# A change to a kernel

A Trainium2 kernel in Tile for eight cores. Each change is traced through the code before it is run; then its result is given, and at the end why.

## The inputs

From the reference program:

~~~python
kernel_name = 'mk_adaln_ffn_d1_seqx_r4_fa0594'
~~~

The reference program's inputs, by name, type and shape, before any split over the cores:

~~~text
x: bfloat16 [32, 64, 1024]
cond_128: bfloat16 [32, 128]
L0_cond_W0: bfloat16 [128, 128]
L0_cond_b0: bfloat16 [128]
L0_cond_W1: bfloat16 [128, 128]
L0_cond_b1: bfloat16 [128]
L0_cond_W2: bfloat16 [128, 8]
L0_cond_b2: bfloat16 [8]
L0_cond_weight: bfloat16 [8, 64, 64, 1]
L0_cond_bias_k: bfloat16 [8, 64]
L0_ffn_W_base: bfloat16 [1024, 1024]
L0_ffn_gate_W: bfloat16 [8, 1024]
L0_ffn_A: bfloat16 [8, 8, 1024]
L0_ffn_B: bfloat16 [8, 1024, 8]
~~~

## The kernel

This version passes the check below.

~~~python
from concourse import mybir
from concourse import bass
from concourse.replica_groups import get_dma_mask_from_physical
from concourse.libnrt import PhysicalAddress
from concourse.replica_groups import logical_to_physical_core_id
BF = mybir.dt.bfloat16
F32 = mybir.dt.float32
U32 = mybir.dt.uint32
AF = mybir.ActivationFunctionType
ALU = mybir.AluOpType
AX = mybir.AxisListType
ET = mybir.EngineType
N_ARMS = 128
def input_shard_spec():
    eight = ("core_a", "core_b", "hbm")
    return {"x": (eight, None, None), "cond_128": (eight, None)}
def kernel(tc, ins, outs):
    nc = tc.nc
    out = outs[0]
    x_in = ins["x"]
    W_in = ins["L0_ffn_W_base"]
    ps_space = bass.MemoryType.PSUM
    with (
        tc.tile_pool(name="sb", bufs=1) as sb,
        tc.tile_pool(name="tp", bufs=2, space=ps_space) as ps_tp,
        tc.tile_pool(name="xt", bufs=2, space=ps_space) as ps_xt,
        tc.tile_pool(name="sm", bufs=2, space=ps_space) as ps_sm,
        tc.tile_pool(name="op", bufs=2, space=ps_space) as ps_op,
    ):
        def T_(shape, dt, name):
            return sb.tile(shape, dt, name=name, tag=name)
        pieces = [(t, c0, 256) for c0 in range(0, 1024, 256) for t in range(2)]
        NP = len(pieces)
        mine = [T_([128, w], BF, f"mine{j}") for j, (_, _, w) in enumerate(pieces)]
        recv = [T_([128, 7, w], BF, f"recv{j}") for j, (_, _, w) in enumerate(pieces)]
        embT = T_([128, 4], BF, "embT")
        W0 = T_([128, 128], BF, "W0")
        W1 = T_([128, 128], BF, "W1")
        W2 = T_([128, 8], BF, "W2")
        rows = T_([1, 264], BF, "rows")
        wt = T_([128, 4, 64], BF, "wt")
        bk2 = T_([8, 2, 64], BF, "bk2")
        xs = T_([128, 2, 1024], BF, "xs")
        Gn = T_([128, 1024], BF, "Gn")
        Bn = T_([128, 8, 64], BF, "Bn")
        Bl = T_([128, 8, 8, 8], BF, "Bl")
        wq = [T_([128, 1024], BF, f"wq{j}") for j in range(8)]
        ident = T_([128, 128], BF, "ident")
        ones = T_([128, 128], BF, "ones")
        iota8 = T_([128, 8], U32, "iota8")
        hs = T_([128, 2, 128], BF, "hs")
        BD = T_([128, 2, 128], BF, "BD")
        Db = T_([128, 2, 128], BF, "Db")
        Bt = T_([128, 1024], BF, "Bt")
        xv = x_in[:, :, :].rearrange("(t b) i d -> (b i) t d", t=2)
        def dch(ap2d):
            return ap2d.rearrange("p (m c) -> p c m", c=8)
        with tc.manual_schedule(engines={ET.PE, ET.DVE, ET.Activation, ET.SP, ET.Pool}):
            nc.scalar.preload_act_table(AF.Gelu)
            nc.vector.memset(ident[:], 1.0)
            nc.vector.memset(ones[:], 1.0)
            with nc.allow_non_contiguous_dma(reason="small transposed loads"):
                nc.sync.dma_start(out=embT[:], in_=ins["cond_128"][:, :].rearrange("b e -> e b"))
                nc.sync.dma_start(out=W0[:], in_=ins["L0_cond_W0"][:, :])
                nc.sync.dma_start(out=rows[:, 0:128], in_=ins["L0_cond_b0"][:].rearrange("(o k) -> o k", o=1))
                nc.sync.dma_start(out=W1[:], in_=ins["L0_cond_W1"][:, :])
                nc.sync.dma_start(out=rows[:, 128:256], in_=ins["L0_cond_b1"][:].rearrange("(o k) -> o k", o=1))
                nc.sync.dma_start(out=rows[:, 256:264], in_=ins["L0_cond_b2"][:].rearrange("(o k) -> o k", o=1))
                nc.sync.dma_start(out=wt[:], in_=ins["L0_cond_weight"][:, :, :, :].rearrange("(t k) o i u -> (k o) t (i u)", t=4))
                nc.sync.dma_start(out=Gn[8:72, :], in_=ins["L0_ffn_A"][:, :, :].rearrange("e r d -> (e r) d"))
                nc.sync.dma_start(out=xs[:, 0, :], in_=xv[:, 0])
                nc.sync.dma_start(out=wq[0][:], in_=W_in[0:128, :])
                nc.sync.dma_start(out=Bl[:].rearrange("p e l r -> p e (l r)"), in_=ins["L0_ffn_B"][:, :, :].rearrange("e (p l) r -> p e (l r)", l=8))
                nc.sync.dma_start(out=xs[:, 1, :], in_=xv[:, 1])
                for j in range(1, 8):
                    nc.sync.dma_start(out=wq[j][:], in_=W_in[128 * j:128 * j + 128, :])
                nc.gpsimd.dma_start(out=W2[:], in_=ins["L0_cond_W2"][:, :])
                nc.gpsimd.affine_select(out=ident[:], in_=ident[:], compare_op=ALU.is_equal, fill=0.0, base=0, pattern=[[-1, 128]], channel_multiplier=1)
                nc.gpsimd.dma_start(out=Gn[0:8, :], in_=ins["L0_ffn_gate_W"][:, :])
                bsrc = ins["L0_cond_bias_k"][:, :]
                for u in range(2):
                    nc.gpsimd.dma_start(out=bk2[:, u, :], in_=bsrc)
            nc.gpsimd.iota(iota8[:], pattern=[[1, 8]], base=0, channel_multiplier=0, allow_small_or_imprecise_dtypes=True)
            nc.gpsimd.memset(BD[:], 0.0)
            nc.gpsimd.memset(hs[:, :, 64:128], 0.0)
            nc.vector.memset(Bt[64:128, :], 0.0)
            warm = ps_op.tile([128, 512], F32, name="warm", tag="op")
            def warm_up(k, n=4):
                for _ in range(k):
                    nc.tensor.matmul(warm[:, 0:128 * n].rearrange("p (a b) -> p a b", a=n), ones[:], ones[:].unsqueeze(1).to_broadcast([128, n, 128]), start=True, stop=True)
            h1 = T_([128, 4], BF, "h1")
            h2 = T_([128, 4], BF, "h2")
            warm_up(4)
            p1 = ps_sm.tile([128, 4], F32, name="p1", tag="sm")
            nc.tensor.matmul(p1[:], W0[:], embT[:], start=True, stop=False)
            nc.tensor.matmul(p1[:], rows[:, 0:128], ones[0:1, 0:4], start=False, stop=True)
            warm_up(2)
            nc.scalar.activation(h1[:], p1[:], AF.Gelu)
            p2 = ps_sm.tile([128, 4], F32, name="p2", tag="sm")
            nc.tensor.matmul(p2[:], W1[:], h1[:], start=True, stop=False)
            nc.tensor.matmul(p2[:], rows[:, 128:256], ones[0:1, 0:4], start=False, stop=True)
            warm_up(2)
            nc.scalar.activation(h2[:], p2[:], AF.Gelu)
            W2s = T_([128, 8], BF, "W2s")
            b2s = T_([1, 8], BF, "b2s")
            nc.vector.tensor_scalar(W2s[:], W2[:], -0.5, None, ALU.mult)
            nc.vector.tensor_scalar(b2s[:], rows[:, 256:264], -0.5, None, ALU.mult)
            lp = ps_sm.tile([128, 2, 8], F32, name="lp", tag="sm")
            nc.tensor.matmul(lp[:], ones[0:1, :], b2s[:].unsqueeze(1).to_broadcast([1, 2, 8]), start=True, stop=False)
            for b in range(2):
                for t in range(2):
                    nc.tensor.matmul(lp[64 * b:64 * b + 64, t, :], h2[:, 2 * t + b:2 * t + b + 1].to_broadcast([128, 64]), W2s[:], start=False, stop=(t == 1))
            mn = T_([128, 2], F32, "mn")
            th = T_([128, 2, 8], F32, "th")
            rd = T_([128, 2, 8], F32, "rd")
            ex = T_([128, 2, 8], BF, "ex")
            zs = T_([128, 2], F32, "zs")
            rz = T_([128, 2], F32, "rz")
            nc.vector.tensor_reduce(mn[:], lp[:], AX.X, ALU.min)
            for t in range(2):
                nc.scalar.activation(th[:, t, :], lp[:, t, :], AF.Tanh, bias=mn[:, t:t + 1], scale=-1.0)
            wkb = T_([128, 64, 8], BF, "wkb")
            bkT = T_([128, 8], F32, "bkT")
            wkp = ps_tp.tile([128, 4, 128], BF, name="wkp", tag="tp")
            for t in range(4):
                for b in range(2):
                    nc.tensor.transpose(wkp[64 * b:64 * b + 64, t, :], wt[:, t, :], ident[:])
            nc.scalar.copy(wkb[:].rearrange("p o (t k) -> p t k o", t=4), wkp[:].rearrange("p t (k o) -> p t k o", k=2))
            nc.vector.tensor_scalar(rd[:], th[:], -1.0, 1.0, ALU.mult, ALU.add)
            nc.vector.reciprocal(rd[:], rd[:])
            for t in range(2):
                nc.vector.scalar_tensor_tensor(ex[:, t, :], th[:, t, :], 1.0, rd[:, t, :], ALU.add, ALU.mult, accum_out=zs[:, t:t + 1])
            prod = T_([128, 2, 64, 8], BF, "prod")
            a1 = T_([128, 2, 64], BF, "a1")
            ag = T_([128, 2], F32, "ag")
            agj = T_([128, 2, 8], F32, "agj")
            def conv_w(eng, t):
                p = prod[:, t]
                eng.tensor_tensor(p, wkb[:], ex[:, t, :].unsqueeze(1).to_broadcast([128, 64, 8]), ALU.mult)
                if t == 0:
                    nc.vector.reciprocal(rz[:], zs[:])
                eng.tensor_tensor(p[:, :, 0:4], p[:, :, 0:4], p[:, :, 4:8], ALU.add)
                eng.tensor_tensor(p[:, :, 0:2], p[:, :, 0:2], p[:, :, 2:4], ALU.add)
                eng.tensor_tensor(a1[:, t], p[:, :, 0], p[:, :, 1], ALU.add)
                for b in range(2):
                    sl = slice(64 * b, 64 * b + 64)
                    eng.tensor_scalar(BD[sl, t, sl], a1[sl, t, :], rz[sl, t:t + 1], None, ALU.mult)
            def conv_b(t):
                nc.vector.scalar_tensor_tensor(agj[:, t, :], bkT[:], 1.0, ex[:, t, :], ALU.mult, ALU.mult, accum_out=ag[:, t:t + 1])
                nc.vector.tensor_scalar(Db[:, t, :], ident[:], ag[:, t:t + 1], rz[:, t:t + 1], ALU.mult, ALU.mult)
            GT = T_([128, 8, 72], BF, "GT")
            xnT = T_([128, 8, 128], BF, "xnT")
            XG = T_([128, 2, 72], BF, "XG")
            xT = T_([128, 2, 8, 128], BF, "xT")
            hsT = T_([128, 2, 128], BF, "hsT")
            WT = [T_([128, 8, 256], BF, f"WT{j}") for j in range(4)]
            ops = {}
            dv, ac = nc.vector.tensor_copy, nc.scalar.copy
            def conv(t, copies):
                for g in range(2):
                    xp = ps_xt.tile([128, 4, 128], F32, name="xp", tag="xp")
                    for c in range(4):
                        nc.tensor.matmul(xp[:, c, :], dch(xs[:, t])[:, 4 * g + c], BD[:, t, :], start=(c == 0), stop=False)
                    nc.tensor.matmul(xp[:], ones[:], Db[:, t, :].unsqueeze(1).to_broadcast([128, 4, 128]), start=False, stop=True)
                    copies[g](xT[:, t, 4 * g:4 * g + 4, :], xp[:])
            def gate(t, lg):
                m8 = T_([128, 8], F32, f"m8{t}")
                ix = T_([128, 8], U32, f"ix{t}")
                nb = T_([128, 1], F32, f"nb{t}")
                tg = T_([128, 8], F32, f"tg{t}")
                eq = T_([128, 2, 8], F32, f"eq{t}")
                mk = T_([128, 8], F32, f"mk{t}")
                wd = T_([128, 8], F32, f"wd{t}")
                nc.vector.max(m8[:], lg[:, 0:8])
                nc.vector.tensor_scalar(nb[:], m8[:, 0:1], m8[:, 1:2], -0.5, ALU.add, ALU.mult)
                nc.vector.max_index(ix[:], m8[:], lg[:, 0:8])
                nc.scalar.activation(tg[:], lg[:, 0:8], AF.Tanh, bias=nb[:])
                nc.vector.tensor_tensor(eq[:], iota8[:].unsqueeze(1).to_broadcast([128, 2, 8]), ix[:, 0:2].unsqueeze(2).to_broadcast([128, 2, 8]), ALU.is_equal)
                nc.vector.tensor_tensor(mk[:], eq[:, 0], eq[:, 1], ALU.add)
                nc.vector.scalar_tensor_tensor(wd[:], tg[:], 1.0, mk[:], ALU.add, ALU.mult)
                nc.vector.tensor_tensor(
                    hs[:, t, 0:64].rearrange("p (e r) -> p e r", e=8),
                    lg[:, 8:72].rearrange("p (e r) -> p e r", e=8),
                    wd[:].unsqueeze(2).to_broadcast([128, 8, 8]),
                    ALU.mult,
                )
            def gate_T(t):
                hp = ps_sm.tile([128, 128], BF, name="hp", tag="sm")
                nc.tensor.transpose(hp[:], hs[:, t, :], ident[:])
                nc.vector.tensor_copy(hsT[:, t, :], hp[:])
            def w_mm(j):
                wp = ps_tp.tile([128, 8, 128], BF, name="wp", tag="tp")
                for c in range(8):
                    nc.tensor.transpose(wp[:, c, :], dch(wq[j][:])[:, c], ident[:])
                return wp
            def w_out(j, wp, copy):
                copy(WT[j // 2][:, :, 128 * (j % 2):128 * (j % 2) + 128], wp[:])
            def main(j):
                t, c0, w = pieces[j]
                op = ps_op.tile([128, 512], F32, name="op", tag="op")
                ops[j] = op
                for c in range(8):
                    nc.tensor.matmul(op[:, 0:w], xT[:, t, c, :], WT[c0 // 256][:, c, :], start=(c == 0), stop=False)
            def finish(j):
                t, c0, w = pieces[j]
                nc.tensor.matmul(ops[j][:, 0:w], hsT[:, t, :], Bt[:, c0:c0 + w], start=False, stop=True)
                nc.vector.tensor_tensor(mine[j][:], ops[j][:, 0:w], xs[:, t, c0:c0 + w], ALU.add)
            conv_w(nc.vector, 0)
            conv_w(nc.gpsimd, 1)
            gp = ps_tp.tile([128, 8, 72], BF, name="gp", tag="tp")
            for c in range(8):
                nc.tensor.transpose(gp[:, c, :], dch(Gn[0:72, :])[:, c], ident[0:72, 0:72])
            ac(GT[:], gp[:])
            xq = ps_tp.tile([128, 8, 128], BF, name="xq", tag="tp")
            for c in range(8):
                nc.tensor.transpose(xq[:, c, :], dch(xs[:, 0])[:, c], ident[:])
            ac(xnT[:], xq[:])
            bkp = ps_sm.tile([128, 8], F32, name="bkp", tag="sm")
            nc.tensor.matmul(bkp[:], bk2[:].rearrange("k u o -> k (u o)"), ident[0:8, 0:8], start=True, stop=True)
            dv(bkT[:], bkp[:])
            conv_b(0)
            xg = ps_sm.tile([128, 2, 72], F32, name="xg", tag="sm")
            for c in range(8):
                nc.tensor.matmul(xg[:, 1, :], ones[:], GT[:, c, :], start=(c == 0), stop=(c == 7))
            w0 = w_mm(0)
            for c in range(8):
                nc.tensor.matmul(xg[:, 0, :], xnT[:, c, :], GT[:, c, :], start=(c == 0), stop=(c == 7))
            w_out(0, w0, ac)
            dv(XG[:], xg[:])
            conv(0, [ac, ac])
            lg0 = ps_sm.tile([128, 72], F32, name="lg", tag="sm")
            nc.tensor.matmul(lg0[:], BD[:, 0, :], XG[:, 0, :], start=True, stop=False)
            nc.tensor.matmul(lg0[:], Db[:, 0, :], XG[:, 1, :], start=False, stop=True)
            dv(Bn[:].rearrange("p l (e r) -> p l e r", e=8), Bl[:].rearrange("p e l r -> p l e r"))
            gate(0, lg0)
            bp = ps_tp.tile([64, 8, 128], BF, name="bp", tag="tp")
            for l in range(8):
                nc.tensor.transpose(bp[:, l, :], Bn[:, l], ident[:])
            ac(Bt[0:64, :].rearrange("p (o l) -> p l o", l=8), bp[:])
            w1 = w_mm(1)
            w_out(1, w1, ac)
            conv_b(1)
            gate_T(0)
            conv(1, [dv, ac])
            main(0)
            finish(0)
            lg1 = ps_sm.tile([128, 72], F32, name="lg", tag="sm")
            for c in range(8):
                nc.tensor.matmul(lg1[:], xT[:, 1, c, :], GT[:, c, :], start=(c == 0), stop=(c == 7))
            main(1)
            gate(1, lg1)
            w2 = w_mm(2)
            w_out(2, w2, ac)
            w3 = w_mm(3)
            w_out(3, w3, ac)
            gate_T(1)
            finish(1)
            main(2)
            finish(2)
            w4 = w_mm(4)
            w_out(4, w4, ac)
            main(3)
            finish(3)
            w5 = w_mm(5)
            w_out(5, w5, dv)
            w6 = w_mm(6)
            w_out(6, w6, ac)
            main(4)
            finish(4)
            w7 = w_mm(7)
            w_out(7, w7, ac)
            main(5)
            finish(5)
            main(6)
            finish(6)
            main(7)
            finish(7)
        ov = out[:, :, :].flatten().rearrange("(r t p c) -> r t p c", r=8, t=2, p=128)
        with tc.collective(replica_groups=[list(range(8))], shared_outs=[r[:] for r in recv], sems=NP) as cc:
            for arm in tc.SwitchCoreId([ET.Pool, ET.SP], n=N_ARMS):
                rank = arm.logical % 8
                base = arm.logical - rank
                if rank:
                    dst = PhysicalAddress.from_phys(logical_to_physical_core_id(base, arm.node_id_4), node_id=arm.node_id_4)
                    mask = get_dma_mask_from_physical(arm.pa.phys, dst.phys)
                    for j in range(NP):
                        cc.remote_dma(recv[j][:, rank - 1, :], mine[j][:], remote_sem=cc.sems[j], pid=dst.pnc, routing_id=dst.rid, dma_engine_mask=mask)
                else:
                    inc = 0
                    for r in range(1, 8):
                        src = logical_to_physical_core_id(base + r, arm.node_id_4)
                        inc += get_dma_mask_from_physical(src, arm.pa.phys).bit_count()
                    cc.wait_entry_barrier(synchronizes=[r[:] for r in recv])
                    for j, (t, c0, w) in enumerate(pieces):
                        cols = slice(c0, c0 + w)
                        nc.sync.dma_start(out=ov[0, t, :, cols], in_=mine[j][:])
                        cc.wait_inc(cc.sems[j], inc, acquire=[recv[j][:]])
                        nc.sync.dma_start(out=ov[1:8, t, :, cols].rearrange("r p c -> p r c"), in_=recv[j][:])
~~~

## The check

Each version is built for the chip and then run in the instruction-level simulator with its race detector on. The run must end, and the outputs must be finite and agree with the reference within bounds. A version can fail by a data race, a semaphore race, a deadlock, NaN or inf, wrong values, a read of memory that it has not written, or a refusal by the build. The simulator fills memory that was never written with NaN and refuses most reads of bytes that still belong to an earlier tile. Tile gives a tile its slot at its first write; tiles of one tag take their slots in the order in which the code first writes them, while other ready work may be reordered; a deadlock over slots is found when the kernel is built. The race detector takes semaphore waits and drains, with what follows from them, as order. Queue order serves between TensorE's matmuls and transposes, except in the row-tile case below; on another engine it does not order a compute instruction's write after an earlier compute instruction's read, whatever the distance. It also counts as data races, when nothing orders them, two engines on one PSUM bank and 32-partition quadrant, reads included; two matmuls from different row tiles of one tiling mode into one bank and quadrant; and two Pool instructions in which different Q7 cores both read or both write the same 16 partitions, the cores being counted from each operand's start partition. A wait on an engine's compute instruction covers its earlier compute instructions. Most reads of SBUF or PSUM bytes last written under another tensor's name are refused, padding included.

## Change 1, to the kernel above

~~~diff
--- before.py
+++ after.py
@@ -25,7 +25,7 @@
         tc.tile_pool(name="tp", bufs=2, space=ps_space) as ps_tp,
         tc.tile_pool(name="xt", bufs=2, space=ps_space) as ps_xt,
         tc.tile_pool(name="sm", bufs=2, space=ps_space) as ps_sm,
-        tc.tile_pool(name="op", bufs=2, space=ps_space) as ps_op,
+        tc.tile_pool(name="op", bufs=4, space=ps_space) as ps_op,
     ):
         def T_(shape, dt, name):
             return sb.tile(shape, dt, name=name, tag=name)
@@ -44,7 +44,8 @@
         Gn = T_([128, 1024], BF, "Gn")
         Bn = T_([128, 8, 64], BF, "Bn")
         Bl = T_([128, 8, 8, 8], BF, "Bl")
-        wq = [T_([128, 1024], BF, f"wq{j}") for j in range(8)]
+        wq = [T_([128, 1024], BF, f"wq{j}") for j in range(4)]
+        wb = [T_([128, 8, 256], BF, f"wb{j}") for j in range(2)]
         ident = T_([128, 128], BF, "ident")
         ones = T_([128, 128], BF, "ones")
         iota8 = T_([128, 8], U32, "iota8")
@@ -63,17 +64,22 @@
                 nc.sync.dma_start(out=embT[:], in_=ins["cond_128"][:, :].rearrange("b e -> e b"))
                 nc.sync.dma_start(out=W0[:], in_=ins["L0_cond_W0"][:, :])
                 nc.sync.dma_start(out=rows[:, 0:128], in_=ins["L0_cond_b0"][:].rearrange("(o k) -> o k", o=1))
-                nc.sync.dma_start(out=W1[:], in_=ins["L0_cond_W1"][:, :])
                 nc.sync.dma_start(out=rows[:, 128:256], in_=ins["L0_cond_b1"][:].rearrange("(o k) -> o k", o=1))
+                nc.sync.dma_start(out=wt[:], in_=ins["L0_cond_weight"][:, :, :, :].rearrange("(t k) o i u -> (k o) t (i u)", t=4))
                 nc.sync.dma_start(out=rows[:, 256:264], in_=ins["L0_cond_b2"][:].rearrange("(o k) -> o k", o=1))
-                nc.sync.dma_start(out=wt[:], in_=ins["L0_cond_weight"][:, :, :, :].rearrange("(t k) o i u -> (k o) t (i u)", t=4))
+                nc.sync.dma_start(out=xs[:, 0, :], in_=xv[:, 0])
+                for j in range(2):
+                    nc.sync.dma_start(out=wq[j][:], in_=W_in[128 * j:128 * j + 128, :])
                 nc.sync.dma_start(out=Gn[8:72, :], in_=ins["L0_ffn_A"][:, :, :].rearrange("e r d -> (e r) d"))
-                nc.sync.dma_start(out=xs[:, 0, :], in_=xv[:, 0])
-                nc.sync.dma_start(out=wq[0][:], in_=W_in[0:128, :])
                 nc.sync.dma_start(out=Bl[:].rearrange("p e l r -> p e (l r)"), in_=ins["L0_ffn_B"][:, :, :].rearrange("e (p l) r -> p e (l r)", l=8))
                 nc.sync.dma_start(out=xs[:, 1, :], in_=xv[:, 1])
-                for j in range(1, 8):
+                for j in range(2, 4):
                     nc.sync.dma_start(out=wq[j][:], in_=W_in[128 * j:128 * j + 128, :])
+                for j in range(2):
+                    for q in range(4):
+                        src = W_in[512 + 256 * j:768 + 256 * j, 256 * q:256 * (q + 1)].rearrange("(b l) f -> l b f", l=32)
+                        nc.sync.dma_start(out=wb[j][32 * q:32 * (q + 1)], in_=src)
+                nc.gpsimd.dma_start(out=W1[:], in_=ins["L0_cond_W1"][:, :])
                 nc.gpsimd.dma_start(out=W2[:], in_=ins["L0_cond_W2"][:, :])
                 nc.gpsimd.affine_select(out=ident[:], in_=ident[:], compare_op=ALU.is_equal, fill=0.0, base=0, pattern=[[-1, 128]], channel_multiplier=1)
                 nc.gpsimd.dma_start(out=Gn[0:8, :], in_=ins["L0_ffn_gate_W"][:, :])
@@ -84,22 +90,23 @@
             nc.gpsimd.memset(BD[:], 0.0)
             nc.gpsimd.memset(hs[:, :, 64:128], 0.0)
             nc.vector.memset(Bt[64:128, :], 0.0)
-            warm = ps_op.tile([128, 512], F32, name="warm", tag="op")
+            warm = ps_xt.tile([128, 512], F32, name="warm", tag="xp")
             def warm_up(k, n=4):
                 for _ in range(k):
                     nc.tensor.matmul(warm[:, 0:128 * n].rearrange("p (a b) -> p a b", a=n), ones[:], ones[:].unsqueeze(1).to_broadcast([128, n, 128]), start=True, stop=True)
+            dv, ac = nc.vector.tensor_copy, nc.scalar.copy
             h1 = T_([128, 4], BF, "h1")
             h2 = T_([128, 4], BF, "h2")
             warm_up(4)
             p1 = ps_sm.tile([128, 4], F32, name="p1", tag="sm")
             nc.tensor.matmul(p1[:], W0[:], embT[:], start=True, stop=False)
             nc.tensor.matmul(p1[:], rows[:, 0:128], ones[0:1, 0:4], start=False, stop=True)
-            warm_up(2)
+            warm_up(1)
             nc.scalar.activation(h1[:], p1[:], AF.Gelu)
             p2 = ps_sm.tile([128, 4], F32, name="p2", tag="sm")
-            nc.tensor.matmul(p2[:], W1[:], h1[:], start=True, stop=False)
-            nc.tensor.matmul(p2[:], rows[:, 128:256], ones[0:1, 0:4], start=False, stop=True)
-            warm_up(2)
+            nc.tensor.matmul(p2[:], rows[:, 128:256], ones[0:1, 0:4], start=True, stop=False)
+            nc.tensor.matmul(p2[:], W1[:], h1[:], start=False, stop=True)
+            warm_up(1)
             nc.scalar.activation(h2[:], p2[:], AF.Gelu)
             W2s = T_([128, 8], BF, "W2s")
             b2s = T_([1, 8], BF, "b2s")
@@ -116,46 +123,42 @@
             ex = T_([128, 2, 8], BF, "ex")
             zs = T_([128, 2], F32, "zs")
             rz = T_([128, 2], F32, "rz")
+            rzh = T_([128, 2], F32, "rzh")
             nc.vector.tensor_reduce(mn[:], lp[:], AX.X, ALU.min)
             for t in range(2):
                 nc.scalar.activation(th[:, t, :], lp[:, t, :], AF.Tanh, bias=mn[:, t:t + 1], scale=-1.0)
             wkb = T_([128, 64, 8], BF, "wkb")
             bkT = T_([128, 8], F32, "bkT")
-            wkp = ps_tp.tile([128, 4, 128], BF, name="wkp", tag="tp")
+            wkp = ps_xt.tile([128, 4, 128], BF, name="wkp", tag="xp")
             for t in range(4):
                 for b in range(2):
                     nc.tensor.transpose(wkp[64 * b:64 * b + 64, t, :], wt[:, t, :], ident[:])
             nc.scalar.copy(wkb[:].rearrange("p o (t k) -> p t k o", t=4), wkp[:].rearrange("p t (k o) -> p t k o", k=2))
-            nc.vector.tensor_scalar(rd[:], th[:], -1.0, 1.0, ALU.mult, ALU.add)
-            nc.vector.reciprocal(rd[:], rd[:])
+            for t in range(2):
+                nc.vector.tensor_scalar(rd[:, t], th[:, t], -1.0, 1.0, ALU.mult, ALU.add)
+            for t in range(2):
+                nc.vector.reciprocal(rd[:, t], rd[:, t])
             for t in range(2):
                 nc.vector.scalar_tensor_tensor(ex[:, t, :], th[:, t, :], 1.0, rd[:, t, :], ALU.add, ALU.mult, accum_out=zs[:, t:t + 1])
             prod = T_([128, 2, 64, 8], BF, "prod")
-            a1 = T_([128, 2, 64], BF, "a1")
             ag = T_([128, 2], F32, "ag")
             agj = T_([128, 2, 8], F32, "agj")
             def conv_w(eng, t):
                 p = prod[:, t]
                 eng.tensor_tensor(p, wkb[:], ex[:, t, :].unsqueeze(1).to_broadcast([128, 64, 8]), ALU.mult)
-                if t == 0:
-                    nc.vector.reciprocal(rz[:], zs[:])
                 eng.tensor_tensor(p[:, :, 0:4], p[:, :, 0:4], p[:, :, 4:8], ALU.add)
                 eng.tensor_tensor(p[:, :, 0:2], p[:, :, 0:2], p[:, :, 2:4], ALU.add)
-                eng.tensor_tensor(a1[:, t], p[:, :, 0], p[:, :, 1], ALU.add)
                 for b in range(2):
                     sl = slice(64 * b, 64 * b + 64)
-                    eng.tensor_scalar(BD[sl, t, sl], a1[sl, t, :], rz[sl, t:t + 1], None, ALU.mult)
+                    eng.tensor_tensor(BD[sl, t, sl], p[sl, :, 0], p[sl, :, 1], ALU.add)
             def conv_b(t):
                 nc.vector.scalar_tensor_tensor(agj[:, t, :], bkT[:], 1.0, ex[:, t, :], ALU.mult, ALU.mult, accum_out=ag[:, t:t + 1])
-                nc.vector.tensor_scalar(Db[:, t, :], ident[:], ag[:, t:t + 1], rz[:, t:t + 1], ALU.mult, ALU.mult)
+                nc.vector.tensor_scalar(Db[:, t, :], ident[:], ag[:, t:t + 1], None, ALU.mult)
             GT = T_([128, 8, 72], BF, "GT")
-            xnT = T_([128, 8, 128], BF, "xnT")
-            XG = T_([128, 2, 72], BF, "XG")
             xT = T_([128, 2, 8, 128], BF, "xT")
             hsT = T_([128, 2, 128], BF, "hsT")
-            WT = [T_([128, 8, 256], BF, f"WT{j}") for j in range(4)]
+            WT = [T_([128, 8, 256], BF, f"WT{j}") for j in range(2)] + [T_([128, 8, 8, 32], BF, f"WT{j}") for j in range(2, 4)]
             ops = {}
-            dv, ac = nc.vector.tensor_copy, nc.scalar.copy
             def conv(t, copies):
                 for g in range(2):
                     xp = ps_xt.tile([128, 4, 128], F32, name="xp", tag="xp")
@@ -163,6 +166,11 @@
                         nc.tensor.matmul(xp[:, c, :], dch(xs[:, t])[:, 4 * g + c], BD[:, t, :], start=(c == 0), stop=False)
                     nc.tensor.matmul(xp[:], ones[:], Db[:, t, :].unsqueeze(1).to_broadcast([128, 4, 128]), start=False, stop=True)
                     copies[g](xT[:, t, 4 * g:4 * g + 4, :], xp[:])
+            def gate_mm(t):
+                lg = ps_sm.tile([128, 72], F32, name="lg", tag="sm")
+                for c in range(8):
+                    nc.tensor.matmul(lg[:], xT[:, t, c, :], GT[:, c, :], start=(c == 0), stop=(c == 7))
+                return lg
             def gate(t, lg):
                 m8 = T_([128, 8], F32, f"m8{t}")
                 ix = T_([128, 8], U32, f"ix{t}")
@@ -172,9 +180,9 @@
                 mk = T_([128, 8], F32, f"mk{t}")
                 wd = T_([128, 8], F32, f"wd{t}")
                 nc.vector.max(m8[:], lg[:, 0:8])
-                nc.vector.tensor_scalar(nb[:], m8[:, 0:1], m8[:, 1:2], -0.5, ALU.add, ALU.mult)
+                nc.vector.tensor_scalar(nb[:], m8[:, 0:1], m8[:, 1:2], rzh[:, t:t + 1], ALU.add, ALU.mult)
                 nc.vector.max_index(ix[:], m8[:], lg[:, 0:8])
-                nc.scalar.activation(tg[:], lg[:, 0:8], AF.Tanh, bias=nb[:])
+                nc.scalar.activation(tg[:], lg[:, 0:8], AF.Tanh, bias=nb[:], scale=rz[:, t:t + 1])
                 nc.vector.tensor_tensor(eq[:], iota8[:].unsqueeze(1).to_broadcast([128, 2, 8]), ix[:, 0:2].unsqueeze(2).to_broadcast([128, 2, 8]), ALU.is_equal)
                 nc.vector.tensor_tensor(mk[:], eq[:, 0], eq[:, 1], ALU.add)
                 nc.vector.scalar_tensor_tensor(wd[:], tg[:], 1.0, mk[:], ALU.add, ALU.mult)
@@ -187,7 +195,7 @@
             def gate_T(t):
                 hp = ps_sm.tile([128, 128], BF, name="hp", tag="sm")
                 nc.tensor.transpose(hp[:], hs[:, t, :], ident[:])
-                nc.vector.tensor_copy(hsT[:, t, :], hp[:])
+                dv(hsT[:, t, :], hp[:])
             def w_mm(j):
                 wp = ps_tp.tile([128, 8, 128], BF, name="wp", tag="tp")
                 for c in range(8):
@@ -195,82 +203,74 @@
                 return wp
             def w_out(j, wp, copy):
                 copy(WT[j // 2][:, :, 128 * (j % 2):128 * (j % 2) + 128], wp[:])
+            def w_dve(j, h):
+                nc.vector.transpose(WT[2 + j][:, 2 * h:2 * h + 2], wb[j][:, 2 * h:2 * h + 2].rearrange("p b (l c) -> p b c l", c=8))
+            def w_rhs(n, c):
+                return WT[n][:, c, :] if n < 2 else WT[n][:, :, c, :]
             def main(j):
                 t, c0, w = pieces[j]
-                op = ps_op.tile([128, 512], F32, name="op", tag="op")
+                op = ps_op.tile([128, 256], F32, name="op", tag="op")
                 ops[j] = op
                 for c in range(8):
-                    nc.tensor.matmul(op[:, 0:w], xT[:, t, c, :], WT[c0 // 256][:, c, :], start=(c == 0), stop=False)
+                    nc.tensor.matmul(op[:], xT[:, t, c, :], w_rhs(c0 // 256, c), start=(c == 0), stop=False)
             def finish(j):
                 t, c0, w = pieces[j]
-                nc.tensor.matmul(ops[j][:, 0:w], hsT[:, t, :], Bt[:, c0:c0 + w], start=False, stop=True)
-                nc.vector.tensor_tensor(mine[j][:], ops[j][:, 0:w], xs[:, t, c0:c0 + w], ALU.add)
+                nc.tensor.matmul(ops[j][:], hsT[:, t, :], Bt[:, c0:c0 + w], start=False, stop=True)
+                nc.vector.scalar_tensor_tensor(mine[j][:], ops[j][:], rz[:, t:t + 1], xs[:, t, c0:c0 + w], ALU.mult, ALU.add)
             conv_w(nc.vector, 0)
             conv_w(nc.gpsimd, 1)
-            gp = ps_tp.tile([128, 8, 72], BF, name="gp", tag="tp")
-            for c in range(8):
-                nc.tensor.transpose(gp[:, c, :], dch(Gn[0:72, :])[:, c], ident[0:72, 0:72])
-            ac(GT[:], gp[:])
-            xq = ps_tp.tile([128, 8, 128], BF, name="xq", tag="tp")
-            for c in range(8):
-                nc.tensor.transpose(xq[:, c, :], dch(xs[:, 0])[:, c], ident[:])
-            ac(xnT[:], xq[:])
+            w0 = w_mm(0)
+            w_out(0, w0, ac)
             bkp = ps_sm.tile([128, 8], F32, name="bkp", tag="sm")
             nc.tensor.matmul(bkp[:], bk2[:].rearrange("k u o -> k (u o)"), ident[0:8, 0:8], start=True, stop=True)
             dv(bkT[:], bkp[:])
             conv_b(0)
-            xg = ps_sm.tile([128, 2, 72], F32, name="xg", tag="sm")
+            nc.vector.reciprocal(rz[:], zs[:])
+            nc.vector.tensor_scalar(rzh[:], rz[:], -0.5, None, ALU.mult)
+            conv(0, [ac, ac])
+            w1 = w_mm(1)
+            w_out(1, w1, dv)
+            gp = ps_tp.tile([128, 8, 72], BF, name="gp", tag="tp")
             for c in range(8):
-                nc.tensor.matmul(xg[:, 1, :], ones[:], GT[:, c, :], start=(c == 0), stop=(c == 7))
-            w0 = w_mm(0)
-            for c in range(8):
-                nc.tensor.matmul(xg[:, 0, :], xnT[:, c, :], GT[:, c, :], start=(c == 0), stop=(c == 7))
-            w_out(0, w0, ac)
-            dv(XG[:], xg[:])
-            conv(0, [ac, ac])
-            lg0 = ps_sm.tile([128, 72], F32, name="lg", tag="sm")
-            nc.tensor.matmul(lg0[:], BD[:, 0, :], XG[:, 0, :], start=True, stop=False)
-            nc.tensor.matmul(lg0[:], Db[:, 0, :], XG[:, 1, :], start=False, stop=True)
+                nc.tensor.transpose(gp[:, c, :], dch(Gn[0:72, :])[:, c], ident[0:72, 0:72])
+            dv(GT[:], gp[:])
+            lg0 = gate_mm(0)
             dv(Bn[:].rearrange("p l (e r) -> p l e r", e=8), Bl[:].rearrange("p e l r -> p l e r"))
-            gate(0, lg0)
             bp = ps_tp.tile([64, 8, 128], BF, name="bp", tag="tp")
             for l in range(8):
                 nc.tensor.transpose(bp[:, l, :], Bn[:, l], ident[:])
+            gate(0, lg0)
             ac(Bt[0:64, :].rearrange("p (o l) -> p l o", l=8), bp[:])
-            w1 = w_mm(1)
-            w_out(1, w1, ac)
+            main(0)
             conv_b(1)
+            conv(1, [ac, ac])
             gate_T(0)
-            conv(1, [dv, ac])
-            main(0)
             finish(0)
-            lg1 = ps_sm.tile([128, 72], F32, name="lg", tag="sm")
-            for c in range(8):
-                nc.tensor.matmul(lg1[:], xT[:, 1, c, :], GT[:, c, :], start=(c == 0), stop=(c == 7))
+            lg1 = gate_mm(1)
+            gate(1, lg1)
             main(1)
-            gate(1, lg1)
             w2 = w_mm(2)
             w_out(2, w2, ac)
+            gate_T(1)
+            finish(1)
             w3 = w_mm(3)
             w_out(3, w3, ac)
-            gate_T(1)
-            finish(1)
+            w_dve(0, 0)
+            w_dve(0, 1)
             main(2)
             finish(2)
-            w4 = w_mm(4)
-            w_out(4, w4, ac)
+            w_dve(0, 2)
             main(3)
             finish(3)
-            w5 = w_mm(5)
-            w_out(5, w5, dv)
-            w6 = w_mm(6)
-            w_out(6, w6, ac)
+            w_dve(0, 3)
             main(4)
+            w_dve(1, 0)
             finish(4)
-            w7 = w_mm(7)
-            w_out(7, w7, ac)
             main(5)
+            w_dve(1, 1)
             finish(5)
+            w_dve(1, 2)
+            w_dve(1, 3)
             main(6)
             finish(6)
             main(7)
~~~

### Trace

1. The hunks in order.
- Pools: tag `op` goes from `bufs=2` to `bufs=4`. `tp`, `xt` and `sm` stay at 2.
- `wq` shrinks to 4 tiles, and `wb` (two of [128,8,256] BF) is new.
- DMAs: loads are reordered, W1 moves to the Pool queue, and eight blocked loads fill `wb`.
- `warm` moves to tag `xp`. Warm-ups are fewer, and the two p2 matmuls swap places.
- `wkp` moves to tag `xp`. `rzh` is new, `rd` is computed per t, and `a1` is gone. BD and Db lose the factor `rz`.
- `xnT`, `XG` and the old gate path go. `WT[2]` and `WT[3]` become [128,8,8,32]. `gate_mm` is new.
- `gate` takes `rzh` and `scale=rz`.
- `w_dve` and `w_rhs` are new. `op` becomes [128,256] F32, and `finish` multiplies by `rz`.
- The call order is rewritten. The collective is untouched.

2. PSUM space, from the first hunk. A partition has 16384 bytes in 8 banks of 2048. Tiles of one tag share `bufs` slots sized to the largest tile.
- `tp`: `wp` is [128,8,128] BF, 8*128*2 = 2048 bytes, so 2 slots take 4096.
- `xt`: `xp` is [128,4,128] F32, 2048 bytes, and `warm` is also 2048, so 2 slots take 4096.
- `sm`: the largest is `lg`, 72*4 = 288 bytes, against 256 for `hp`. Raw, 2 slots take 576.
- `op`: 256*4 = 1024 bytes, so raw, 4 slots take 4096.
The raw sum is 12864 bytes, which would fit. The question is whether a slot may be less than a bank.

3. Tile pads a PSUM tile to whole banks, and two live tiles never share a bank. A 1024-byte `op` slot therefore takes 2048, and a `sm` slot also takes 2048. The sum is 4096 + 4096 + 4096 + 4*2048 = 20480 bytes, or 10 banks of 8. The old sum was 2+2+2+2 = 8 banks, exactly full. All five pools are opened in one `with` and stay open through the compute, so none is released to make room. Halving the `op` tile saves nothing under this padding. The request exceeds PSUM by 4096 bytes.

4. Could half-bank slots have been safe instead? `main(1)` would write one half of a bank while `finish(0)` on VectorE reads the other half. The Trainium skill's PSUM page counts any two engines on one bank and quadrant as a collision, at disjoint columns too. Bank padding is what excludes that case, and it agrees with step 3.

5. Blocked weights. For j=0, q=0 the source has 256 rows and 256 columns. With l=32, `(b l) f -> l b f` is [32,8,256], matching `wb[0][0:32]`. For j=1, q=3 the rows are 768..1023, the columns 768..1023 and the partitions 96..127. All 128 partitions of both tiles are written before `w_dve` reads them.

6. The VectorE transpose works in 32x32 blocks. The input holds wb[32q+l', b, 8l+c] = W[512+256j+32b+l', 256q+8l+c]. After it, WT[32q+l, b, c, l'] holds that value. Partition p=32q+l then stands for d = 8p+c, the same split as `dch`. `WT[n][:, :, c, :]` runs over b, l', which is 256 columns in output order. For h=0 and h=3 the b ranges are 0..1 and 6..7. All four h are issued before `main(4)` for j=0 and before `main(6)` for j=1? `w_dve(0, 3)` stands before `main(4)` and `w_dve(1, 3)` before `main(6)`, so the values are right. Pieces 4,5 have c0=512 and index 2; pieces 6,7 have index 3.

7. Does deferring `rz` keep the values? BD and Db now lack 1/zs, so xT, lg and hs are larger by zs per (b,t). Partition 64*b+o of `rz` carries its own b, and output rows are also (b,o). Tanh receives `scale=rz` and bias (m0+m1)*(-0.5*rz), which equals the old argument. The ordering in `max_index` is unchanged by a positive factor. Both terms in `op` are linear in the unscaled data, so `ops*rz + xs` restores the old result. `rz` and `rzh` are written after `zs` and before `gate(0)`. This closes.

8. p2: the bias matmul now has `start=True` and the W1 matmul accumulates over the same [128,4], so the group stays whole. In `xp`, `warm` takes the first slot, `wkp` the second, and conv's first `xp` reuses `warm` after its last matmul. No later `warm_up` exists. That order cannot deadlock.

9. Pool's `conv_w` for t=1 now ends in `tensor_tensor` on `BD[sl, 1, sl]` from `p[sl]`. For b=1 the operands all start at partition 64, so core numbering differs from the full-width Pool ops that wrote `p` and the BD memset. The dependencies are on tracked tiles, and Tile emits the waits. `finish` has one PSUM tensor input, `xs` in SBUF and a pointer scalar, within the VectorE rule of one PSUM tensor.

10. Other slots. `tp` is written as w0, w1, gp, bp, w2, w3, and each is drained by a copy listed before the slot's second reuse. `sm` runs p1, p2, lp, bkp, lg, hp, lg, hp. `lg0` is last read in `gate(0)`, listed before `gate_T(0)`, and lg1 comes after it. These show no cycle.

11. Weighing. The dataflow, block transpose and deferred normalisation hold. The one fault is space: 10 PSUM banks are asked for where 8 exist, which is certain on every schedule and met in the build before anything runs. It rests on padding to a whole bank; raw sizes would fit. The forecast is a refusal by the build for lack of PSUM.

Verdict before the run: the build refuses it (chance of passing: 24 in 100).

### Result

The version was refused by the build.

~~~text
ValueError: Not enough space for pool "op" with 8 kb per partition, max_allocated=0 in MemoryType.PSUM. There was 2 banks left
Pool allocated at kernel.py:33
~~~

## Trying a fix

Step 3 found it: the message's 8 kb for pool "op" is four padded slots of 2048 bytes, while tp, xt and sm leave 2 of 8 banks. The line with `bufs=4` is the fault. `bufs=2` fits, and each `finish(j)` precedes the next `main`.

~~~diff
--- before.py
+++ after.py
@@ -26,5 +26,5 @@
         tc.tile_pool(name="xt", bufs=2, space=ps_space) as ps_xt,
         tc.tile_pool(name="sm", bufs=2, space=ps_space) as ps_sm,
-        tc.tile_pool(name="op", bufs=4, space=ps_space) as ps_op,
+        tc.tile_pool(name="op", bufs=2, space=ps_space) as ps_op,
     ):
         def T_(shape, dt, name):
~~~

The four PSUM pools now take 2+2+2+2 = 8 banks, exactly the space. Piece j+2 reuses the slot of piece j, whose last read in `finish(j)` is listed before it, so no slot cycle arises. What remains is what the refusal hid: the strided four-dimensional `nc.vector.transpose`, and a [128,8,32] moving operand against the two-dimensional `op[:]`. Either may meet a shape check, but the values traced are right. Chance of passing: 80 in 100.

The patched version passed the check.

The run confirms that the four PSUM pools fit with two `op` slots, and neither shape risk named in the forecast came about. It does not prove any hunk alone, and the patched version was not run on a chip. The patch cures the fault and adds no order beyond the slot reuse of the version before the change. It gives up the two extra `op` slots. Taking two banks from `tp`, `xt` or `sm` instead would also bring the count to 8, but no such version was run.

## Why change 1 failed

The rule that decides is that Tile pads each PSUM tile to whole banks, and the PSUM page of the Trainium skill gives 8 banks of 2 KiB per partition. Halving the `op` tile therefore frees no bank. Before the change, `bufs=2` in each of the four pools kept the total at exactly 8, with no bank left for a further slot.

On a chip. The build refuses this version, so no program exists and nothing reaches a chip.

The trace in hindsight. Step 3 decided it, and its padded count holds. Step 4 adds why two half-bank tiles would not have been a safe way to save the space.

The pass of the patched version, which differs only in `bufs`, settles for the simulator the doubts that steps 5 to 10 closed: the blocked loads of `wb`, the 32x32 transposes, the deferred `rz`, the `xp` slots and the Pool operands at partition 64. With four `op` slots these were not run. Step 9 left the Pool waits to Tile without naming them.

To carry over. When a change alters `bufs` or a tile's size in a PSUM pool, or adds such a pool, count whole banks per slot over all pools open together; a 1024-byte tile still takes a full 2 KiB bank.
